# A change to a kernel

A Trainium2 kernel in Tile. Each change is traced through the code before it is run; then its result is given, and at the end why.

## The inputs

From the reference program:

~~~python
kernel_name = 'mk_xattn_ffn_d1_seqx_r4_4ace4d'
~~~

The reference program's inputs, by name, type and shape:

~~~text
x: float32 [32, 100, 256]
ctx_768: float32 [32, 361, 192]
L0_xattn_ln1_g: float32 [256]
L0_xattn_ln1_b: float32 [256]
L0_xattn_ln2_g: float32 [192]
L0_xattn_ln2_b: float32 [192]
L0_xattn_Wq: float32 [256, 256]
L0_xattn_bq: float32 [256]
L0_xattn_Wk: float32 [192, 256]
L0_xattn_bk: float32 [256]
L0_xattn_Wv: float32 [192, 256]
L0_xattn_bv: float32 [256]
L0_xattn_Wo: float32 [256, 256]
L0_xattn_bo: float32 [256]
L0_ffn_ws1: float32 [256, 256]
L0_ffn_bs1: float32 [256]
L0_ffn_ws2: float32 [256, 256]
L0_ffn_bs2: float32 [256]
L0_ffn_We1: float32 [31, 256, 256]
L0_ffn_Be1: float32 [31, 256]
L0_ffn_We2: float32 [31, 256, 256]
L0_ffn_Be2: float32 [31, 256]
L0_ffn_Wr: float32 [256, 31]
L0_ffn_br: float32 [31]
~~~

## The kernel

This version passes the check below. Parts that the changes do not touch are left out, as marked.

~~~python
from contextlib import ExitStack
import concourse.bass as bass
import concourse.tile as tile
from concourse import mybir
from concourse.masks import make_identity, make_upper_triangular
from concourse._compat import with_exitstack
F32 = mybir.dt.float32
BF16 = mybir.dt.bfloat16
I32 = mybir.dt.int32
U32 = mybir.dt.uint32
AF = mybir.ActivationFunctionType
ALU = mybir.AluOpType
AX = mybir.AxisListType
ET = mybir.EngineType
PSUM = bass.MemoryType.PSUM
@with_exitstack
def xattn_ffn(
    ctx: ExitStack,
    tc: tile.TileContext,
    x, ctx_in, ln1_g, ln1_b, ln2_g, ln2_b, Wq, bq, Wk, bk, Wv, bv, Wo, bo,
    ws1, bs1, ws2, bs2, We1, Be1, We2, Be2, Wr, br, out,
):
    nc = tc.nc
    P = 128
    EPS = 1e-5
    B, L1, D1 = x.shape
    L2, D2 = ctx_in.shape[1], ctx_in.shape[2]
    E = Wq.shape[1]
    NE, _, INTER = We1.shape
    NG = NE + 1
    KTOP = 3
    T = B * L1
    NT = T // P
    TPB = 4
    BLOCKS = [range(s, min(s + TPB, NT)) for s in range(0, NT, TPB)]
    C2 = D2 - P
    A2 = C2 + 1
    DA = D2 + 1
    CH = [(s, min(P, L2 - s)) for s in range(0, L2, P)]
    NCH = len(CH)
    GB = 4
    SC = float(E) ** -0.5
    NS = (KTOP * T + (P - 1) * NE) // P
    NONE = float(1 << 20)
    WARM = 12
    CODE, IX, GT, XW = D1, D1 + 1, D1 + 4, D1 + 7
    assert NS <= P and T % P == 0 and NG * TPB == P
    xf = x.rearrange("b l d -> (b l) d")
    of = out.rearrange("b l d -> (b l) d")
    const = ctx.enter_context(tc.tile_pool(name="const", bufs=1))
    ps = ctx.enter_context(tc.tile_pool(name="ps", bufs=4, space=PSUM))
    dram = ctx.enter_context(tc.tile_pool(name="dram", bufs=1, space=bass.MemoryType.DRAM))
    xs_d = dram.tile([NE * T + P, XW], F32, tag="xs_d", name="xs_d")
    y_d = dram.tile([KTOP * T + NS * P, D1], F32, tag="y_d", name="y_d")
    shp = ctx.enter_context(tc.tile_pool(name="shp", bufs=2))
    in_order = ExitStack()
    in_order.enter_context(tc.manual_schedule(engines={ET.PE, ET.DVE, ET.Activation, ET.Pool, ET.SP}))
    pool = nc.gpsimd
    att_ctx = ExitStack()
    att = att_ctx.enter_context(tc.tile_pool(name="att", bufs=1))
    small = att_ctx.enter_context(tc.tile_pool(name="small", bufs=4))
    work = att_ctx.enter_context(tc.tile_pool(name="work", bufs=2))
    def ps_t(name):
        return ps.tile([P, 512], F32, tag="tp", name=name)
    def ps_m(name):
        return ps.tile([P, 512], F32, tag="mm", name=name)
    w2r = const.tile([P, NE, 2 * D1], F32, tag="w2r", name="w2r")
    w2v = We2.rearrange("e (p c) d -> p e (c d)", c=2)
    assert E <= D1 and D1 <= 2 * P
    free_e = [NE]
    def prep_t(n, cols):
        free_e[0] -= 1
        return w2r[:, free_e[0], : n * cols].rearrange("p (n c) -> p n c", n=n)
    def load_w(t_, w, eng):
        rows = w.shape[0]
        n = (rows + P - 1) // P
        if rows % P == 0:
            eng.dma_start(t_, w.rearrange("(c p) e -> p c e", p=P))
        else:
            for c in range(n):
                m = min(P, rows - c * P)
                eng.dma_start(t_[:m, c, :], w[c * P : c * P + m, :])
    ident = const.tile([P, P], F32, tag="ident", name="ident")
# ... lines 84 to 87 left out
    wq_sb, wk_sb, wv_sb, wo_sb = (prep_t(2, E) for _ in range(4))
    load_w(wq_sb, Wq, nc.sync)
    load_w(wk_sb, Wk, nc.sync)
    G1, B1, G2, B2, BQ, BK, BV = range(7)
    for r, v in enumerate((ln1_g, ln1_b, ln2_g, ln2_b, bq, bk, bv)):
        eng = pool if r == BV else nc.sync
        eng.dma_start(vrows[r : r + 1, : v.shape[0]], v[None, :])
    for i in range(WARM):
        nc.tensor.matmul(ps_t(f"warm{i}")[:, :P], ident, ident, start=True, stop=True)
    ZB = 3 * GB - 1
    zring = [att.tile([P, NCH, DA], F32, tag=f"z{q}", name=f"z{q}") for q in range(ZB)]
# ... lines 99 to 101 left out
    def load_ctx(b):
        z = zring[b % ZB]
        full = sum(1 for _, n in CH if n == P)
        nc.sync.dma_start(
            z[:, :full, :D2], ctx_in[b, : full * P, :].rearrange("(c p) d -> p c d", p=P)
        )
        for c in range(full, NCH):
            s, n = CH[c]
            nc.sync.dma_start(z[:n, c, :D2], ctx_in[b, s : s + n, :])
        ztile[b] = z
    xb = [
        const.tile([P, len(tiles), D1], F32, tag=f"x{k}", name=f"x{k}") for k, tiles in enumerate(BLOCKS)
    ]
    def load_x(t, n):
        k, j = divmod(t, TPB)
        nc.sync.dma_start(
            xb[k][:, j : j + n, :], xf[t * P : (t + n) * P, :].rearrange("(t p) d -> p t d", p=P)
        )
# ... lines 120 to 131 left out
    wr_sb = const.tile([P, 2, NE], F32, tag="wr", name="wr")
    br_bc = const.tile([P, NE], F32, tag="br", name="br_bc")
    b1r = const.tile([NG, INTER], F32, tag="b1r", name="b1r")
    b2 = const.tile([P, D1], F32, tag="b2", name="b2")
    ws1_sb = const.tile([P, 2, INTER], F32, tag="ws1", name="ws1_sb")
    ws2_sb = const.tile([P, 2, D1], F32, tag="ws2", name="ws2_sb")
    def load_router():
        nc.sync.dma_start(wr_sb, Wr.rearrange("(p c) e -> p c e", c=2))
        nc.sync.dma_start(br_bc, br[None, :].to_broadcast([P, NE]))
    def load_biases():
        nc.sync.dma_start(b1r[:NE, :], Be1)
        nc.sync.dma_start(b1r[NE:NG, :], bs1[None, :])
        for j in range(TPB):
            nc.sync.dma_start(b2[j * NG : j * NG + NE, :], Be2)
            nc.sync.dma_start(b2[j * NG + NE : (j + 1) * NG, :], bs2[None, :])
    def load_shared():
        nc.sync.dma_start(ws1_sb, ws1.rearrange("(p c) f -> p c f", c=2))
        nc.sync.dma_start(ws2_sb, ws2.rearrange("(p c) d -> p c d", c=2))
    def stats(src, dst, name):
        st = small.tile([P, 6], F32, tag="st", name=f"st_{name}")
        p = src.shape[0]
        nc.vector.bn_stats(st[:p, :], src)
        nc.vector.bn_aggr(dst, st[:p, :])
    GC = GB * NCH
    mhalf = att.tile([P, GC], F32, tag="mhalf", name="mhalf")
    pool.memset(mhalf, -0.5)
    def small_t(n, tag, name, bufs=3):
        return small.tile([P, n], F32, tag=tag, name=f"{tag}_{name}", bufs=bufs)
    def rough(v, n, tag, name):
        y = small_t(n, f"{tag}y", name)
        pool.tensor_tensor(y, v, mhalf[:, :n], ALU.pow)
        return y
    def newton(r, y, v, n, tag, name):
        s = small_t(n, f"{tag}s", name)
        if n == 1:
            nc.vector.tensor_scalar(s, y, y, v, ALU.mult, ALU.mult)
        else:
            nc.vector.tensor_tensor(s, y, y, ALU.mult)
            nc.vector.tensor_tensor(s, s, v, ALU.mult)
        nc.vector.scalar_tensor_tensor(r, s, 3.0, y, ALU.subtract, ALU.mult, reverse0=True)
    def normalise(dst, src, mv, r):
        nc.vector.tensor_scalar(dst, src, mv, r, ALU.subtract, ALU.mult)
    EDGES = [0, 1, 2, 4, 6, *range(8, B, GB), B]
    CG = [range(*e) for e in zip(EDGES, EDGES[1:])]
    CGOF = {b: (g, i) for g, bs in enumerate(CG) for i, b in enumerate(bs)}
    mvc = [att.tile([P, GC, 2], F32, tag=f"mvc{q}", name=f"mvc{q}") for q in range(3)]
# ... lines 178 to 180 left out
    def ctx_stats(b):
        g, i = CGOF[b]
        st = small.tile([P, NCH, 6], F32, tag="stc", name=f"stc_{b}")
        for c, (_, n) in enumerate(CH):
            nc.vector.bn_stats(st[:n, c, :], ztile[b][:n, c, :D2])
        for c, (_, n) in enumerate(CH):
            nc.vector.bn_aggr(mvc[g % 3][:n, i * NCH + c, :], st[:n, c, :])
        if i + 1 == len(CG[g]):
            n = len(CG[g]) * NCH
            vc[g] = small_t(n, f"cv{n}", f"c{g}")
            pool.tensor_scalar(vc[g], mvc[g % 3][:, :n, 1], EPS, 4.0, ALU.add, ALU.mult)
    def ctx_rough(g):
        n = len(CG[g]) * NCH
        yc[g] = rough(vc[g], n, f"c{n}", f"c{g}")
    def ctx_rstd(g):
        n = len(CG[g]) * NCH
        rc[g] = small_t(n, f"cr{n}", f"c{g}")
        newton(rc[g], yc.pop(g), vc.pop(g), n, f"c{n}", f"c{g}")
        bc[g] = small_t(n, f"cb{n}", f"c{g}")
        nc.vector.scalar_tensor_tensor(bc[g], mvc[g % 3][:, :n, 0], -1.0, rc[g], ALU.mult, ALU.mult)
    XEDGES = [0, 2, 4, 6, 8, 12, 16, 20, NT]
    XG = [range(*e) for e in zip(XEDGES, XEDGES[1:])]
    mv1 = att.tile([P, NT, 2], F32, tag="mv1", name="mv1")
    r1 = att.tile([P, NT], F32, tag="r1", name="r1")
    b1x = att.tile([P, NT], F32, tag="b1x", name="b1x")
    yx = {}
    def token_stats(t):
        k, j = divmod(t, TPB)
        stats(xb[k][:, j, :], mv1[:, t, :], f"x{t}")
    def token_rough(g):
        n, ts = len(XG[g]), slice(XG[g][0], XG[g][-1] + 1)
        v = small_t(n, f"xv{n}", f"x{g}", 1)
        pool.tensor_scalar(v, mv1[:, ts, 1], 4.0 * (1.0 + EPS), 4.0 * EPS * EPS, ALU.mult, ALU.add)
        yx[g] = v, rough(v, n, f"x{n}", f"x{g}")
    def token_rstd(g):
        n, ts = len(XG[g]), slice(XG[g][0], XG[g][-1] + 1)
        v, y = yx.pop(g)
        newton(r1[:, ts], y, v, n, f"x{n}", f"x{g}")
        nc.vector.scalar_tensor_tensor(b1x[:, ts], mv1[:, ts, 0], -1.0, r1[:, ts], ALU.mult, ALU.mult)
    vcol = att.tile([P, 2, 8], F32, tag="vcol", name="vcol")
    g1s = att.tile([P, 2], F32, tag="g1s", name="g1s")
    def vectors():
        pt = ps_t("pv")
        for c in range(2):
            nc.tensor.transpose(pt[:, 8 * c : 8 * c + 8], vrows[:8, c * P : (c + 1) * P], ident[:8, :8])
        nc.vector.tensor_copy(vcol.rearrange("p c v -> p (c v)"), pt[:, :16])
        nc.vector.tensor_scalar(g1s, vcol[:, :, G1], SC, None, ALU.mult)
    KD1 = [(c, P) for c in range(D1 // P)]
    KD2 = [(0, P), (1, C2)]
    NEC = E // P
    AUG = [(0, 0, P), (1, P, A2)]
    def transposed(w_sb, kd, dst, name):
        rows = sum(m for _, m in kd)
        for ec in range(NEC):
            pt = ps_t(f"pt_{name}{ec}")
            for c, m in kd:
                nc.tensor.transpose(
                    pt[:, c * P : c * P + m], w_sb[:m, c, ec * P : (ec + 1) * P], ident[:m, :m]
                )
            nc.scalar.copy(dst[:, ec, :rows], pt[:, :rows])
    def bias_cols(w_sb, kd, ln_b, bias, dst, name):
        for ec in range(NEC):
            pb = ps_m(f"{name}{ec}")
            for c, m in kd:
                nc.tensor.matmul(
                    pb[:, :1], w_sb[:m, c, ec * P : (ec + 1) * P], vcol[:m, c, ln_b : ln_b + 1],
                    start=(c == 0), stop=(c == len(kd) - 1),
                )
            nc.vector.tensor_tensor(dst(ec), pb[:, :1], vcol[:, ec, bias : bias + 1], ALU.add)
    wqT, wkT, wvT = (prep_t(NEC, n) for n in (D1, DA, DA))
    bqc = att.tile([P, NEC], F32, tag="bqc", name="bqc")
    m_sb = att.tile([P, 2, DA], F32, tag="m", name="m_sb")
    c_sb = att.tile([P, 2], F32, tag="c", name="c_sb")
    wvo = att.tile([P, 2, D1 + 1], F32, tag="wvo", name="wvo")
    qk = const.tile([P, 2, T], F32, tag="qk", name="qk")
# ... lines 256 to 274 left out
    def fold_values():
        for c, s, m in AUG:
            pw = ps_m(f"pw{c}")
            for ec in range(NEC):
                nc.tensor.matmul(
                    pw[:m, :D1], wvT[:, ec, s : s + m], wo_sb[:, ec, :],
                    start=(ec == 0), stop=(ec == NEC - 1),
                )
            nc.scalar.activation(wvo[:m, c, :D1], pw[:m, :D1], AF.Copy, scale=vcol[:m, c, G2 : G2 + 1])
        nc.vector.tensor_tensor(wvo[C2:A2, 1, :D1], wvo[C2:A2, 1, :D1], bo_t[C2:A2, :], ALU.add)
        nc.vector.memset(wvo[C2:A2, 1, D1 : D1 + 1], 1.0)
    b1c = const.tile([P, 2, NG], F32, tag="b1c", name="b1c")
    def shared_biases():
        for c in range(2):
            pt = ps_t(f"pb{c}")
            nc.tensor.transpose(pt[:, :NG], b1r[:, c::2], ident[:NG, :NG])
            nc.vector.tensor_copy(b1c[:, c, :], pt[:, :NG])
    def iota_t(shape, name, pattern, base=0, mult=0, pool=const):
        t_ = pool.tile(shape, F32, tag=name, name=name)
        nc.gpsimd.iota(
            t_, pattern=pattern, base=base, channel_multiplier=mult, allow_small_or_imprecise_dtypes=True
        )
        return t_
    pool.memset(wvo, 0.0)
    iota_u = const.tile([P, NE], U32, tag="iota_u", name="iota_u")
    pool.iota(iota_u, pattern=[[1, NE]], base=0, channel_multiplier=0)
    iota_p = iota_t([P, 1], "iota_p", [[0, 1]], mult=1)
    codes = iota_t([P, NT], "codes", [[KTOP * P, NT]], mult=KTOP)
    ecap = iota_t([P, NE], "ecap", [[T, NE]])
    tri = prep_t(1, P)[:, 0, :]
    make_upper_triangular(nc, tri, 1.0, diag=False)
    before = const.tile([P, P], BF16, tag="before", name="before")
    pool.tensor_copy(before, tri)
    ones = const.tile([P, P], BF16, tag="ones", name="ones")
    pool.memset(ones, 1.0)
    GM = 4
    iota0 = iota_t([P, NE], "iota0", [[1, NE]])
    dump = iota_t([P, P], "dump", [[P, P]], base=KTOP * T, mult=1)
    transposed(wq_sb, KD1, wqT, "q")
    transposed(wk_sb, KD2, wkT, "k")
    ctx_stats(0)
    ctx_rough(0)
    vectors()
    for t in XG[0]:
        token_stats(t)
    token_rough(0)
    bias_cols(wq_sb, KD1, B1, BQ, lambda ec: bqc[:, ec : ec + 1], "bqc")
    bias_cols(wk_sb, KD2, B2, BK, lambda ec: wkT[:, ec, D2:DA], "bkc")
    ctx_rstd(0)
    token_rstd(0)
    kk = iota_t([P, GM, KTOP], "kk", [[0, GM], [1, KTOP]])
    one, oh, onesf = (
        const.tile([P, n], F32, tag=name, name=name) for name, n in (("one", NE), ("oh", NG), ("onesf", P))
    )
    for t_ in (one, onesf):
        pool.memset(t_, 1.0)
    pool.memset(oh, 0.0)
    mv2 = const.tile([P, NT, 2], F32, tag="mv2", name="mv2")
    r2 = const.tile([P, NT, 3], F32, tag="r2", name="r2")
    def residual_factors(ts):
        pool.tensor_scalar(r2[:, ts, 1], r2[:, ts, 0], 1.0, None, ALU.add)
        pool.tensor_tensor(r2[:, ts, 2], r2[:, ts, 0], mv2[:, ts, 0], ALU.mult)
        pool.tensor_scalar(r2[:, ts, 2], r2[:, ts, 2], -1.0, None, ALU.mult)
    zT, zx = {}, {}
    def token_norm(t):
        k, j = divmod(t, TPB)
        zx[t] = work.tile([P, D1], F32, tag="zx", name=f"zx_{t}")
        nc.scalar.activation(
            zx[t], xb[k][:, j, :], AF.Identity, bias=b1x[:, t : t + 1], scale=r1[:, t : t + 1]
        )
    def token_transpose(t):
        pt = ps_t(f"px_{t}")
        z = zx.pop(t)
        for c in range(2):
            nc.tensor.transpose(pt[:, c * P : (c + 1) * P], z[:, c * P : (c + 1) * P], ident)
        zT[t] = work.tile([P, 2, P], F32, tag="zT", name=f"zT_{t}")
        nc.scalar.copy(zT[t].rearrange("p c q -> p (c q)"), pt[:, : 2 * P])
    def token_project(t):
        z = zT.pop(t)
        pq = ps_m(f"pq_{t}")
        for c, s, m in AUG:
# ... lines 356 to 364 left out
    RING = 6 * P
    cT = att.tile([P, 2, RING], F32, tag="cT", name="cT")
    zTr, att_e, att_eT = {}, {}, {}
    FULL = sum(1 for _, n in CH if n == P)
    def ctx_normalise(b):
        g, i = CGOF[b]
        z = ztile[b]
        for c, (_, n) in enumerate(CH):
            u = i * NCH + c
            zc, rs = z[:n, c, :D2], rc[g][:n, u : u + 1]
            if c == NCH - 1:
                nc.scalar.activation(zc, zc, AF.Identity, bias=bc[g][:n, u : u + 1], scale=rs)
            else:
                normalise(zc, zc, mvc[g % 3][:n, u, 0:1], rs)
    def ctx_transpose(b):
        z = ztile[b]
        z2T = work.tile([P, 2, L2], F32, tag="z2T", name=f"z2T_{b}")
        for a, s, m in AUG:
            pt = ps_t(f"pz_{b}_{a}")
            for c, (ks, n) in enumerate(CH):
                nc.tensor.transpose(pt[:m, ks : ks + n], z[:n, c, s : s + m], ident[:n, :n])
            nc.scalar.copy(z2T[:m, a, :], pt[:m, :L2])
        zTr[b] = z2T
    def scores(b):
        z2T = zTr.pop(b)
        pss = ps_m(f"pss_{b}")
        for a, _, m in AUG:
            nc.tensor.matmul(
                pss[:L1, :L2], qk[:m, a, b * L1 : (b + 1) * L1], z2T[:m, a, :],
                start=(a == 0), stop=(a == 1),
            )
        nm = small.tile([P, 1], F32, tag="nm", name=f"nm_{b}")
        nc.vector.tensor_reduce(nm[:L1, :], pss[:L1, :L2], AX.X, ALU.max, negate=True)
        att_e[b] = pss, nm
    def exponentials(b):
        pss, nm = att_e[b]
        ex = work.tile([P, L2], F32, tag="ex", name=f"ex_{b}")
        nc.scalar.activation(ex[:L1, :], pss[:L1, :L2], AF.Exp, bias=nm[:L1, :])
        att_e[b] = ex
    def exp_transpose(b):
        ex = att_e.pop(b)
        exT = work.tile([P, NCH, L1], F32, tag="exT", name=f"exT_{b}")
# ... lines 407 to 416 left out
    def weighted(b):
        z, exT = ztile.pop(b), att_eT.pop(b)
        for a, s, m in AUG:
# ... lines 420 to 425 left out
            while q < L1:
                col = (b * L1 + q) % RING
                n = min(L1 - q, RING - col)
                nc.scalar.copy(cT[:m, a, col : col + n], pw[:m, q : q + n])
                q += n
    def project_out(t):
        k, j = divmod(t, TPB)
        xt = xb[k][:, j, :]
        po = ps_m(f"po_{t}")
        for a, _, m in AUG:
            nc.tensor.matmul(
                po[:, : D1 + 1], cT[:m, a, t * P % RING : t * P % RING + P], wvo[:m, a, :], start=(a == 0), stop=(a == 1)
            )
        rd = small.tile([P, 1], F32, tag="rd", name=f"rd_{t}")
        nc.vector.reciprocal(rd, po[:, D1 : D1 + 1])
        nc.vector.scalar_tensor_tensor(xt, po[:, :D1], rd, xt, ALU.mult, ALU.add)
        stats(xt, mv2[:, t, :], f"m{t}")
    xT = [qk[:, :, tiles[0] * P : (tiles[0] + len(tiles)) * P] for tiles in BLOCKS]
    gates = const.tile([P, 2, TPB, NG], F32, tag="gates", name="gates")
    nc.gpsimd.memset(gates, 1.0)
    written = {}
    spacer = const.tile([P, 1], F32, tag="spacer", name="spacer")
    def apart():
        nc.gpsimd.memset(spacer, 0.0)
    def scatter(group, dst, index, src):
        ins = nc.gpsimd.indirect_dma_start(
            out=dst, out_offset=bass.IndirectOffsetOnAxis(ap=index, axis=0), in_=src, in_offset=None
        ).ins
        if written.setdefault(group, []):
            tc.declare_no_dep(ins, group=group, reason="each row is written once")
        tc.add_to_no_dep_group(group, ins)
        written[group].append(ins.name)
    none = const.tile([P, XW], F32, tag="none", name="none")
    nc.gpsimd.memset(none, 0.0)
    nc.gpsimd.memset(none[:, CODE : CODE + 1], NONE)
    CLEAR = 4
    xse = xs_d[: NE * T, :].rearrange("(e r) w -> e r w", r=T)[:, :P, :].rearrange("e p w -> p e w")
    def clear(k):
        first_, last_ = k * NE // CLEAR, (k + 1) * NE // CLEAR
        nc.sync.dma_start(
            xse[:, first_:last_, :], none[:, None, :].to_broadcast([P, last_ - first_, XW])
        )
        if k == 0:
            nc.sync.dma_start(xs_d[NE * T :, :], none)
    def reads(group, ins):
        for name in written[group]:
            tc.add_manual_dep(
                ins.ins, name,
                mybir.DependencyInfo(mybir.DependencyClass.Sync, mybir.DependencyReason.DATA),
                reason="reads scattered rows",
            )
    cnt = const.tile([P, NE], F32, tag="cnt", name="cnt")
    eT = const.tile([1, 2 * P], I32, tag="eT", name="eT")
    gT, routing, rows = {}, {}, {}
    gT_done = []
    sums = [iota_t([P, NE], "first", [[T // P, NE]])]
    def tile_of(t):
        k, j = divmod(t, TPB)
        return xb[k][:, j, :], xT[k], slice(j * P, (j + 1) * P)
    def residual(t):
        xt, _, _ = tile_of(t)
        nc.vector.tensor_scalar(xt, xt, r2[:, t, 1:2], r2[:, t, 2:3], ALU.mult, ALU.add)
    EARLY = 2
    v2 = {}
    def route_var(ts):
        v2[ts[0]] = small_t(len(ts), f"mv{len(ts)}", f"m{ts[0]}")
        pool.tensor_scalar(v2[ts[0]], mv2[:, ts[0] : ts[-1] + 1, 1], EPS, 4.0, ALU.add, ALU.mult)
    def route_rough(ts):
        v2[ts[0]] = v2[ts[0]], rough(v2[ts[0]], len(ts), f"m{len(ts)}", f"m{ts[0]}")
    def route_rstd(ts):
        n, t = len(ts), ts[0]
        v, y = v2.pop(t)
        newton(r2[:, t : t + n, 0], y, v, n, f"m{n}", f"m{t}")
    def route_norm(t):
        xt, _, _ = tile_of(t)
        row = rows[t] = work.tile([P, XW], F32, tag="xl", name=f"xl_{t}", bufs=5)
        normalise(row[:, :D1], xt, mv2[:, t, 0:1], r2[:, t, 0:1])
    def route_turn(t):
        _, xk, tok = tile_of(t)
        pt = ps_t(f"pl_{t}")
        for c in range(2):
            nc.tensor.transpose(pt[:, c * P : (c + 1) * P], rows[t][:, c:D1:2], ident)
        nc.scalar.copy(xk[:, :, tok], pt[:, : 2 * P].rearrange("p (c q) -> p c q", c=2))
    def route_logits(t):
        _, xk, tok = tile_of(t)
        pr = routing[t] = ps_m(f"pr_{t}")
        for c in range(2):
            nc.tensor.matmul(pr[:, :NE], xk[:, c, tok], wr_sb[:, c, :], start=(c == 0), stop=(c == 1))
    def route_choice(t):
        pr = routing[t]
        lg = small.tile([P, NE], F32, tag="lg", name=f"lg_{t}")
        nc.vector.tensor_tensor(lg, pr[:, :NE], br_bc, ALU.add)
        m8 = small.tile([P, 8], F32, tag="m8", name=f"m8_{t}")
        nc.vector.max(m8, lg)
        i8 = small.tile([P, 8], U32, tag="i8", name=f"i8_{t}")
        nc.vector.max_index(i8, m8, lg)
        eq = small.tile([P, KTOP, NE], F32, tag="eq3", name=f"eq3_{t}", bufs=4)
        nc.vector.tensor_tensor(
            eq, iota_u[:, None, :].to_broadcast([P, KTOP, NE]),
            i8[:, :KTOP, None].to_broadcast([P, KTOP, NE]),
            ALU.is_equal,
        )
        mk = small.tile([P, NE], BF16, tag="mk", name=f"mk_{t}")
        nc.vector.tensor_reduce(mk, eq.rearrange("p k e -> p e k"), AX.X, ALU.max)
        routing[t] = (mk, eq, lg, m8, i8)
    def route_exp(t):
        mk, eq, lg, m8, i8 = routing[t]
        nm = small.tile([P, 1], F32, tag="nmr", name=f"nmr_{t}")
        nc.scalar.mul(nm, m8[:, 0:1], -1.0)
        er = small.tile([P, NE], F32, tag="er", name=f"er_{t}")
        se = small.tile([P, 1], F32, tag="se", name=f"se_{t}")
        nc.scalar.activation(er, lg, AF.Exp, bias=nm, accum_out=se)
        e3 = small.tile([P, KTOP], F32, tag="e3", name=f"e3_{t}")
        nc.scalar.activation(e3, m8[:, :KTOP], AF.Exp, bias=nm)
        nc.scalar.activation(rows[t][:, IX : IX + KTOP], i8[:, :KTOP], AF.Copy, bias=1.0)
        nc.scalar.copy(rows[t][:, CODE : CODE + 1], codes[:, t : t + 1])
        routing[t] = (mk, eq, er, se, e3)
    def route_gates(t):
        mk, eq, er, se, e3 = routing[t]
        rs = small.tile([P, 1], F32, tag="rs", name=f"rs_{t}")
        nc.vector.reciprocal(rs, se)
        nc.vector.scalar_tensor_tensor(gates[:, t // TPB % 2, t % TPB, :NE], mk, rs, er, ALU.mult, ALU.mult)
        routing[t] = (mk, eq, e3, rs)
    def route_shares(t):
        e3, rs = routing[t][2:]
        nc.scalar.activation(rows[t][:, GT : GT + KTOP], e3, AF.Copy, scale=rs)
    def route_count(t):
        mk, eq = routing.pop(t)[:2]
        pp = ps_m(f"pp_{t}")
        nc.tensor.matmul(pp[:, :NE], onesf, sums[t], start=True, stop=False)
        nc.tensor.matmul(pp[:, :NE], before, mk, start=False, stop=True)
        if t + 1 == NT:
            nc.tensor.matmul(pp[:, 32 : 32 + NE], onesf, sums[t], start=True, stop=False)
            nc.tensor.matmul(pp[:, 32 : 32 + NE], ones, mk, start=False, stop=True)
        else:
            sums.append(const.tile([P, NE], F32, tag="sums", name=f"sums_{t}", bufs=2))
            pool.tensor_tensor(sums[t + 1], sums[t], mk, ALU.add)
        routing[t] = (pp, eq)
    def route_slots(t):
        pp, eq = routing.pop(t)
        nc.vector.tensor_tensor(eq, eq, pp[:, None, :NE].to_broadcast([P, KTOP, NE]), ALU.mult)
        su = routing[t] = small.tile([P, KTOP], U32, tag="su", name=f"su_{t}", bufs=6)
        nc.vector.tensor_reduce(su, eq, AX.X, ALU.max)
        if t + 1 == NT:
            nc.vector.tensor_tensor(cnt, pp[:, 32 : 32 + NE], ecap, ALU.subtract)
    def route_scatter(t):
        su, row = routing.pop(t), rows.pop(t)
        if t // TPB < EARLY:
            residual_factors(slice(t, t + 1))
        for q in range(KTOP):
            apart()
            scatter("xs", xs_d, su[:, q : q + 1], row)
    def early_residual(t):
        xt, _, _ = tile_of(t)
        nc.scalar.activation(xt, xt, AF.Identity, bias=r2[:, t, 2:3], scale=r2[:, t, 1:2])
    def route_transpose(t):
        k, j = divmod(t, TPB)
        if j + 1 == len(BLOCKS[k]):
            pg = ps_t(f"pg_{t}")
            nc.tensor.transpose(pg[:, :P], gates[:, k % 2, :, :].rearrange("p j e -> p (j e)"), ident)
            gT_done.append(k)
            gT[k] = const.tile([P, P], F32, tag=f"gT{k}", name=f"gT_{k}")
            nc.scalar.copy(gT[k], pg[:, :P])
    hs = {}
    phs = {}
    def shared_half(k, f, psum):
        n = len(BLOCKS[k]) * P
        ph = phs[k, f] = psum(f"phs_{k}_{f}")
        for c in range(2):
            nc.tensor.matmul(
                ph[:, :n], ws1_sb[:, c, f::2], xT[k][:, c, :], start=(c == 0), stop=(c == 1)
            )
    def shared_gelu(k):
        n = len(BLOCKS[k]) * P
        h = hs[k] = shp.tile([P, 2, 512], F32, tag="hs", name=f"hs_{k}")
        for f in range(2):
            nc.scalar.activation(
                h[:, f, :n], phs.pop((k, f))[:, :n], AF.Gelu, bias=b1c[:, f, NE : NE + 1]
            )
    def shared_first(k):
        for f in range(2):
            shared_half(k, f, ps_m)
        shared_gelu(k)
    pys = {}
    def shared_bias(t):
        k, j = divmod(t, TPB)
        py = pys[t] = (ps_m if j % 2 else ps_t)(f"pys_{t}")
        js = slice(j * NG, (j + 1) * NG)
        nc.tensor.matmul(py[:, :D1], gT[k][js, :], b2[js, :], start=True, stop=False)
    def shared_mm(t):
        k, j = divmod(t, TPB)
        h, py = hs[k], pys[t]
        for f in range(2):
            nc.tensor.matmul(
                py[:, :D1], h[:, f, j * P : (j + 1) * P], ws2_sb[:, f, :], start=False, stop=(f == 1)
            )
    def shared_add(t):
        xt, _, _ = tile_of(t)
        nc.vector.tensor_tensor(xt, pys.pop(t)[:, :D1], xt, ALU.add)
    def shared_second(k):
        for t in BLOCKS[k]:
            shared_bias(t)
        for t in BLOCKS[k]:
            shared_mm(t)
            shared_add(t)
    def at(t):
        return 1 - (-(t + 1) * P // L1)
    def projected(i):
        return [t for t in range(NT) if t * P // L1 == i]
# ... lines 635 to 642 left out
    AHEAD = ZB - 3
# ... lines 644 to 657 left out
    for i in range(B + 5):
        now, norm, logits, slots = ([t for t in range(NT) if at(t) == i - d] for d in range(4))
# ... lines 660 to 721 left out
        for t in logits:
            route_logits(t)
        for t in projected(i) if i else ():
            token_project(t)
        for t in projected(i + 1):
# ... lines 727 to 733 left out
        if now:
            route_var(now)
        for t in slots if i <= B else ():
            route_transpose(t)
        if i == 1:
# ... lines 739 to 748 left out
        if i == B + 3:
            shared_half(1, 0, ps_m)
    residual_factors(slice(EARLY * TPB, NT))
    shared_gelu(0)
    shared_half(1, 1, ps_m)
    for t in BLOCKS[0]:
        shared_bias(t)
    for t in range(2):
        shared_mm(t)
    shared_gelu(1)
    att_ctx.close()
    sel = ctx.enter_context(tc.tile_pool(name="sel", bufs=1, reuse_waits="tile"))
    def sel_t(shape, name, dt=F32):
        return sel.tile(shape, dt, tag=name, name=name)
    cnt_i = sel_t([P, NE], "cnt_i", I32)
    nc.vector.tensor_scalar(cnt_i, cnt, float(P - 1), None, ALU.add)
    nt_i = sel_t([P, NE], "nt_i", I32)
    nc.vector.tensor_scalar(nt_i, cnt_i, 7, None, ALU.logical_shift_right)
    ntf = sel_t([P, NE], "ntf")
    nc.vector.tensor_copy(ntf, nt_i)
    ends = sel_t([P, NE], "ends")
    nc.vector.tensor_tensor_scan(ends, one, ntf, 0.0, ALU.mult, ALU.add)
    ind = sel_t([P, NE], "ind")
    ei = sel_t([P, 1], "ei")
    st0 = sel_t([P, 1], "st0")
    nc.vector.scalar_tensor_tensor(ind, ends, iota_p, one, ALU.is_le, ALU.mult, accum_out=ei)
    nc.vector.scalar_tensor_tensor(ind, ends, iota_p, ntf, ALU.is_le, ALU.mult, accum_out=st0)
    nn = sel_t([P, 1], "nn")
    nc.vector.scalar_tensor_tensor(ind, iota0, ei, cnt, ALU.is_equal, ALU.mult, accum_out=nn)
    j128 = sel_t([P, 1], "j128")
    nc.vector.tensor_scalar(j128, iota_p, st0, float(P), ALU.subtract, ALU.mult)
    start = sel_t([P, 1], "start")
    nc.vector.scalar_tensor_tensor(start, nn, float(-P), j128, ALU.add, ALU.min)
    nc.vector.tensor_scalar(start, start, 0.0, None, ALU.max)
    both = sel_t([P, 2], "both")
    nc.vector.scalar_tensor_tensor(both[:, 1:2], ei, float(T), start, ALU.mult, ALU.add)
    ec = both[:, 0:1]
    nc.vector.tensor_scalar(ec, ei, float(NE - 1), None, ALU.min)
    off = sel_t([P, 1], "off")
    nc.vector.tensor_tensor(off, j128, start, ALU.subtract)
    diag = sel_t([P, 2 * P], "diag")
    nc.vector.tensor_scalar(diag[:, :P], ident, off, None, ALU.mult)
    ec1 = sel_t([P, 1], "ec1")
    nc.vector.tensor_scalar(ec1, ec, 1.0, None, ALU.add)
    nc.vector.tensor_scalar(diag[:, P:], ident, ec1, None, ALU.mult)
    nc.vector.tensor_scalar(oh[:, :NE], iota0, ec, None, ALU.is_equal)
    p_ec = ps_t("p_ec")
    for c in range(2):
        nc.tensor.transpose(p_ec[:1, c * P : (c + 1) * P], both[:, c : c + 1], ident)
    p_bc = ps_m("p_bc")
    nc.tensor.matmul(p_bc[:, : 2 * P], onesf, diag, start=True, stop=True)
    p_oh = ps_t("p_oh")
    nc.tensor.transpose(p_oh[:NG, :P], oh, ident)
    nc.vector.tensor_copy(eT, p_ec[:1, : 2 * P])
    ohT = sel_t([NG, P], "ohT")
    nc.scalar.copy(ohT, p_oh[:NG, :P])
    ebc = const.tile([P, P], F32, tag="ebc", name="ebc")
    nc.scalar.copy(ebc, p_bc[:, P : 2 * P])
# ... lines 807 to 809 left out
    PACK, BITS = 4, 5
    e4 = sel_t([1, P], "e4")
    nc.vector.tensor_copy(e4, p_ec[:1, :P])
    e4 = e4.rearrange("o (g k) -> o g k", k=PACK)
    ep = sel_t([1, P // PACK], "ep")
    nc.vector.tensor_copy(ep, e4[:, :, 0])
    for k in range(1, PACK):
        nc.vector.scalar_tensor_tensor(ep, e4[:, :, k], float(1 << (BITS * k)), ep, ALU.mult, ALU.add)
    epT = sel_t([1, P // PACK], "epT", I32)
    nc.vector.tensor_copy(epT, ep)
    spare = const.tile([P, P], F32, tag="spare", name="spare")
    nc.vector.tensor_scalar(spare, p_bc[:, :P], iota_p, NONE, ALU.is_gt, ALU.mult)
    tot_i = sel_t([1, 1], "tot_i", I32)
    nc.vector.scalar_tensor_tensor(tot_i, spare[0:1, 0:1], 0.0, ends[0:1, NE - 1 : NE], ALU.mult, ALU.add)
    b1t = const.tile([P, 2, P], F32, tag="b1t", name="b1t")
    for c in range(2):
        pm = ps_m(f"p_b1_{c}")
        nc.tensor.matmul(pm[:, :P], b1r[:, c::2], ohT, start=True, stop=True)
        nc.scalar.copy(b1t[:, c, :], pm[:, :P])
    shared_mm(3)
    for t in range(2, TPB):
        shared_add(t)
    for k in range(gT_done[-1] + 1, len(BLOCKS)):
        route_transpose(BLOCKS[k][-1])
    slot_ctx = ExitStack()
    hpool = slot_ctx.enter_context(tc.tile_pool(name="hpool", bufs=4, reuse_waits="tile"))
    wexp = slot_ctx.enter_context(tc.tile_pool(name="wexp", bufs=8, reuse_waits="tile"))
    w1v = We1.rearrange("e (p c) f -> e p (c f)", c=2)
    w2f = w2r.rearrange("p e q -> p (e q)")
    xg, yrow, gate, w1t, xgT, hT = {}, {}, {}, {}, {}, {}
    CLAMPED = "the numbers are bounded on the chip"
    def numbers(eng, src, first_, n, hi, **kw):
        _, vals = nc.values_load_multi_w_load_instructions(
            src[0:1, first_ : first_ + n], engines=[eng], min_val=0, max_val=hi,
            skip_runtime_bounds_check_because=CLAMPED, **kw,
        )
        return vals
    packed = []
    def fetch(q):
        tiles = range(q * GM, min((q + 1) * GM, NS))
        def rows_of():
            rs = numbers(ET.SP, eT, P + tiles[0], len(tiles), NE * T)
            g = xg[q] = hpool.tile([P, GM, XW], F32, tag="xg", name=f"xg_{q}", bufs=3)
            for j, i in enumerate(tiles):
                reads("xs", nc.sync.dma_start(g[:, j, :], xs_d[bass.ds(rs[j], P), :]))
        def weights():
            es = numbers(ET.SP, eT, tiles[0], len(tiles), NE - 1)
            for j, i in enumerate(tiles):
                w1t[i] = wexp.tile([P, 2 * INTER], F32, tag="w1", name=f"w1_{i}")
                nc.sync.dma_start(w1t[i], w1v[bass.ds(es[j], 1), :, :].rearrange("o p q -> p (o q)"))
        rows_of()
        weights()
    def sort_out(q):
        n = min(GM, NS - q * GM)
        s = slice(q * GM, q * GM + n)
        g = xg[q][:, :n, :]
        eq = hpool.tile([P, GM, KTOP], F32, tag="eq", name=f"eq_{q}", bufs=2)
        nc.vector.tensor_tensor(
            eq[:, :n, :], g[:, :, IX : IX + KTOP], ebc[:, s, None].to_broadcast([P, n, KTOP]), ALU.is_equal
        )
        ge = hpool.tile([P, GM, KTOP], F32, tag="ge", name=f"ge_{q}", bufs=2)
        nc.vector.tensor_tensor(ge[:, :n, :], eq[:, :n, :], g[:, :, GT : GT + KTOP], ALU.mult)
        gate[q] = hpool.tile([P, GM], F32, tag="gate", name=f"gate_{q}")
        nc.vector.tensor_reduce(gate[q][:, :n], ge[:, :n, :], AX.X, ALU.add)
        cd = hpool.tile([P, GM, 1 + KTOP], F32, tag="cd", name=f"cd_{q}", bufs=2)
        nc.vector.tensor_tensor(cd[:, :n, 0], g[:, :, CODE], spare[:, s], ALU.add)
        nc.vector.tensor_tensor(cd[:, :n, 1:], eq[:, :n, :], kk[:, :n, :], ALU.mult)
        yrow[q] = hpool.tile([P, GM], U32, tag="yrow", name=f"yrow_{q}")
        yf = hpool.tile([P, GM], F32, tag="yf", name=f"yf_{q}", bufs=2)
        nc.vector.tensor_reduce(yf[:, :n], cd[:, :n, :], AX.X, ALU.add)
        nc.vector.tensor_tensor(yrow[q][:, :n], yf[:, :n], dump[:, s], ALU.min)
    def turn(i):
        g = xg[i // GM][:, i % GM, :D1]
        pt = ps_t(f"pg_{i}")
        for c in range(2):
            nc.tensor.transpose(pt[:, c * P : (c + 1) * P], g[:, c::2], ident)
        xgT[i] = hpool.tile([P, 2, P], F32, tag="xgT", name=f"xgT_{i}")
        nc.vector.tensor_copy(xgT[i].rearrange("p c s -> p (c s)"), pt[:, : 2 * P])
    def first(i):
        w1, z = w1t.pop(i), xgT.pop(i)
        ph = ps_m(f"ph_{i}")
        w1s = w1.rearrange("p (c f) -> p c f", c=2)
        for f in range(2):
            for c in range(2):
                nc.tensor.matmul(
                    ph[:, f * P : (f + 1) * P], w1s[:, c, f::2], z[:, c, :], start=(c == 0), stop=(c == 1)
                )
        hT[i] = hpool.tile([P, 2, P], F32, tag="hT", name=f"hT_{i}")
        for f in range(2):
            nc.scalar.activation(
                hT[i][:, f, :], ph[:, f * P : (f + 1) * P], AF.Gelu, bias=b1t[:, f, i : i + 1]
            )
    def second(i):
        h = hT.pop(i)
        py = ps_t(f"py_{i}")
        e = ((packed[i // PACK] >> (BITS * (i % PACK))) & ((1 << BITS) - 1)).with_bounds(min_val=0, max_val=NE - 1)
        ga, yr = (v[i // GM][:, i % GM : i % GM + 1] for v in (gate, yrow))
        for f in range(2):
            nc.tensor.matmul(
                py[:, :D1], h[:, f, :], w2f[:, bass.ds(e * (2 * D1) + f * D1, D1)],
                start=(f == 0), stop=(f == 1),
            )
        ys = hpool.tile([P, D1], F32, tag="ys", name=f"ys_{i}", bufs=4)
        if i % 2:
            nc.scalar.activation(ys, py[:, :D1], AF.Copy, scale=ga)
        else:
            nc.vector.tensor_scalar(ys, py[:, :D1], ga, None, ALU.mult)
        apart()
        scatter("y", y_d, yr, ys)
    NU = 92
    FIRST, SECOND = 2, 4
    def run(first_, last_):
        qs = range(first_ // GM, (last_ + GM - 1) // GM)
        for i in range(first_, last_ + SECOND):
            q = i // GM
            if i % GM == 0 and q + 2 in qs:
                fetch(q + 2)
            if i == first_ + 3:
                sort_out(q)
            if i % GM == 3 and q + 1 in qs:
                sort_out(q + 1)
            if first_ == 0 and i % GM == 1 and q + EARLY * TPB < NT:
                residual(q + EARLY * TPB)
            if i < last_:
                turn(i)
            if first_ <= i - FIRST < last_:
                first(i - FIRST)
            if first_ <= i - SECOND:
                second(i - SECOND)
    def registers():
        packed.extend(
            numbers(ET.PE, epT, 0, (NS + PACK - 1) // PACK, (1 << (PACK * BITS)) - 1, bass_reorder=False)
        )
        return nc.values_load_multi_w_load_instructions(
            tot_i, min_val=0, max_val=NS, skip_runtime_bounds_check_because=CLAMPED, bass_reorder=False
        )[1][0]
    fetch(0)
    fetch(1)
    shared_second(1)
    total = registers()
    run(0, NU)
    in_order.close()
    with tc.If(total > NU):
        fetch(NU // GM)
        fetch(NU // GM + 1)
        run(NU, NS)
    yv = y_d[: KTOP * T, :].rearrange("(t p k) d -> t p (k d)", p=P, k=KTOP)
    slot_ctx.close()
    ypool = ctx.enter_context(tc.tile_pool(name="ypool", bufs=5, reuse_waits="tile"))
    y3s = {}
    def collect(k):
        y3 = y3s[k] = ypool.tile([P, TPB, KTOP, D1], F32, tag="y3", name=f"y3_{k}")
        for j, t in enumerate(BLOCKS[k]):
            reads("y", nc.sync.dma_start(y3[:, j, :, :].rearrange("p k d -> p (k d)"), yv[t]))
    def total_of(k):
        y3 = y3s.pop(k)
        n, width = len(BLOCKS[k]), TPB if k < len(BLOCKS) - 2 else TPB // 2
        for j in range(0, n, width):
            js = slice(j, min(j + width, n))
            xt = xb[k][:, js, :]
            nc.vector.tensor_tensor(y3[:, js, 0, :], y3[:, js, 0, :], y3[:, js, 1, :], ALU.add)
            nc.vector.tensor_tensor(xt, xt, y3[:, js, 2, :], ALU.add)
            nc.vector.tensor_tensor(xt, xt, y3[:, js, 0, :], ALU.add)
    def store(k):
        tiles = BLOCKS[k]
        n = len(tiles) * P
        eng = pool if k < len(BLOCKS) - 2 else nc.scalar
        eng.dma_start(
            of[tiles[0] * P : tiles[0] * P + n, :].rearrange("(t p) d -> p t d", p=P), xb[k]
        )
    for k in range(5):
        collect(k)
    TAIL = "f2 f3 e2 t0 s0 f4 t1 s1 e3 t2 s2 f5 t3 s3 e4 f6 t4 s4 t5 e5 s5 e6 t6 s6"
    what = {"f": shared_first, "e": shared_second, "t": total_of, "s": store}
    with tc.manual_schedule(engines={ET.PE, ET.DVE, ET.Activation, ET.Pool}):
        for step in TAIL.split():
            k = int(step[1:])
            what[step[0]](k)
            if step[0] == "t" and k + 5 < len(BLOCKS):
                collect(k + 5)
_INS = [
    "x", "ctx_768",
    "L0_xattn_ln1_g", "L0_xattn_ln1_b", "L0_xattn_ln2_g", "L0_xattn_ln2_b",
    "L0_xattn_Wq", "L0_xattn_bq", "L0_xattn_Wk", "L0_xattn_bk",
    "L0_xattn_Wv", "L0_xattn_bv", "L0_xattn_Wo", "L0_xattn_bo",
    "L0_ffn_ws1", "L0_ffn_bs1", "L0_ffn_ws2", "L0_ffn_bs2",
    "L0_ffn_We1", "L0_ffn_Be1", "L0_ffn_We2", "L0_ffn_Be2", "L0_ffn_Wr", "L0_ffn_br",
]
_OUTS = [((32, 100, 256), "float32")]
def kernel(**inputs):
# ... lines 1000 to 1003 left out
    from concourse.bass_utils import run_bass_kernel_spmd as _run
    nc = _bacc.Bacc("TRN2", target_bir_lowering=False, num_devices=1)
    arrays, args = {}, []
    for name in _INS:
        a = _np.ascontiguousarray(inputs[name])
        arrays[f"in_{name}_dram"] = a
        args.append(nc.dram_tensor(f"in_{name}_dram", a.shape, _mybir.dt.from_np(a.dtype), kind="ExternalInput").ap())
    for i, (shape, dtype) in enumerate(_OUTS):
        dt = _mybir.dt.from_np(_np.dtype(dtype))
        args.append(nc.dram_tensor(f"out_{i}_dram", shape, dt, kind="ExternalOutput").ap())
    with _tile.TileContext(nc) as tc:
        xattn_ffn(tc, *args)
    r = _run(nc, [arrays], core_ids=[0])
    got = tuple(r.results[0][f"out_{i}_dram"] for i in range(len(_OUTS)))
    return got[0]
~~~

## The check

Each version is built for the chip and then run in the instruction-level simulator with its race detector on. The run must end, and the outputs must be finite and agree with the reference within bounds. A version can fail by a data race, a semaphore race, a deadlock, NaN or inf, wrong values, a read of memory that it has not written, or a refusal by the build. The simulator fills memory that was never written with NaN and refuses most reads of bytes that still belong to an earlier tile. Tile gives a tile its slot at its first write; tiles of one tag take their slots in the order in which the code first writes them, while other ready work may be reordered; a deadlock over slots is found when the kernel is built.

## Change 1, to the kernel above

~~~diff
--- before.py
+++ after.py
@@ -41,6 +41,7 @@
     GB = 4
     SC = float(E) ** -0.5
     NS = (KTOP * T + (P - 1) * NE) // P
+    NU, NA, EB = 92, 40, 3
     NONE = float(1 << 20)
     WARM = 12
     CODE, IX, GT, XW = D1, D1 + 1, D1 + 4, D1 + 7
@@ -309,6 +310,8 @@
     pool.memset(ones, 1.0)
     GM = 4
     iota0 = iota_t([P, NE], "iota0", [[1, NE]])
+    iota1 = iota_t([P, NE], "iota1", [[1, NE]], base=NE)
+    item = iota_t([P, 1], "item", [[0, 1]], mult=P)
     dump = iota_t([P, P], "dump", [[P, P]], base=KTOP * T, mult=1)
     transposed(wq_sb, KD1, wqT, "q")
     transposed(wk_sb, KD2, wkT, "k")
@@ -324,7 +327,7 @@
     token_rstd(0)
     kk = iota_t([P, GM, KTOP], "kk", [[0, GM], [1, KTOP]])
     one, oh, onesf = (
-        const.tile([P, n], F32, tag=name, name=name) for name, n in (("one", NE), ("oh", NG), ("onesf", P))
+        const.tile([P, n], F32, tag=name, name=name) for name, n in (("one", 2 * NE), ("oh", NG), ("onesf", P))
     )
     for t_ in (one, onesf):
         pool.memset(t_, 1.0)
@@ -467,14 +470,15 @@
         )
         if k == 0:
             nc.sync.dma_start(xs_d[NE * T :, :], none)
-    def reads(group, ins):
-        for name in written[group]:
+    def reads(group, ins, names=None):
+        for name in names or written[group]:
             tc.add_manual_dep(
                 ins.ins, name,
                 mybir.DependencyInfo(mybir.DependencyClass.Sync, mybir.DependencyReason.DATA),
                 reason="reads scattered rows",
             )
-    cnt = const.tile([P, NE], F32, tag="cnt", name="cnt")
+    upto = const.tile([P, 2 * NE], F32, tag="upto", name="upto")
+    cnt = upto[:, NE:]
     eT = const.tile([1, 2 * P], I32, tag="eT", name="eT")
     gT, routing, rows = {}, {}, {}
     gT_done = []
@@ -558,6 +562,8 @@
             nc.tensor.matmul(pp[:, 32 : 32 + NE], onesf, sums[t], start=True, stop=False)
             nc.tensor.matmul(pp[:, 32 : 32 + NE], ones, mk, start=False, stop=True)
         else:
+            if t == EB * TPB:
+                nc.tensor.matmul(pp[:, 32 : 32 + NE], onesf, sums[t], start=True, stop=True)
             sums.append(const.tile([P, NE], F32, tag="sums", name=f"sums_{t}", bufs=2))
             pool.tensor_tensor(sums[t + 1], sums[t], mk, ALU.add)
         routing[t] = (pp, eq)
@@ -566,8 +572,9 @@
         nc.vector.tensor_tensor(eq, eq, pp[:, None, :NE].to_broadcast([P, KTOP, NE]), ALU.mult)
         su = routing[t] = small.tile([P, KTOP], U32, tag="su", name=f"su_{t}", bufs=6)
         nc.vector.tensor_reduce(su, eq, AX.X, ALU.max)
-        if t + 1 == NT:
-            nc.vector.tensor_tensor(cnt, pp[:, 32 : 32 + NE], ecap, ALU.subtract)
+        if t == EB * TPB or t + 1 == NT:
+            dst = upto[:, :NE] if t + 1 < NT else cnt
+            nc.vector.tensor_tensor(dst, pp[:, 32 : 32 + NE], ecap, ALU.subtract)
     def route_scatter(t):
         su, row = routing.pop(t), rows.pop(t)
         if t // TPB < EARLY:
@@ -760,32 +767,34 @@
     sel = ctx.enter_context(tc.tile_pool(name="sel", bufs=1, reuse_waits="tile"))
     def sel_t(shape, name, dt=F32):
         return sel.tile(shape, dt, tag=name, name=name)
-    cnt_i = sel_t([P, NE], "cnt_i", I32)
-    nc.vector.tensor_scalar(cnt_i, cnt, float(P - 1), None, ALU.add)
-    nt_i = sel_t([P, NE], "nt_i", I32)
-    nc.vector.tensor_scalar(nt_i, cnt_i, 7, None, ALU.logical_shift_right)
-    ntf = sel_t([P, NE], "ntf")
+    nt_i = sel_t([P, 2 * NE], "nt_i", I32)
+    nc.vector.tensor_scalar(nt_i, upto, float(P - 1), None, ALU.add)
+    nc.vector.tensor_scalar(nt_i, nt_i, -P, None, ALU.bitwise_and)
+    ntf = sel_t([P, 2 * NE], "ntf")
     nc.vector.tensor_copy(ntf, nt_i)
-    ends = sel_t([P, NE], "ends")
+    nc.vector.tensor_tensor(ntf[:, NE:], ntf[:, NE:], ntf[:, :NE], ALU.subtract)
+    ends = sel_t([P, 2 * NE], "ends")
     nc.vector.tensor_tensor_scan(ends, one, ntf, 0.0, ALU.mult, ALU.add)
-    ind = sel_t([P, NE], "ind")
+    ind = sel_t([P, 2 * NE], "ind")
+    vi, st0, fw, nn = (sel_t([P, 1], n) for n in ("vi", "st0", "fw", "nn"))
+    nc.vector.scalar_tensor_tensor(ind, ends, item, one, ALU.is_le, ALU.mult, accum_out=vi)
+    nc.vector.scalar_tensor_tensor(ind, ends, item, ntf, ALU.is_le, ALU.mult, accum_out=st0)
     ei = sel_t([P, 1], "ei")
-    st0 = sel_t([P, 1], "st0")
-    nc.vector.scalar_tensor_tensor(ind, ends, iota_p, one, ALU.is_le, ALU.mult, accum_out=ei)
-    nc.vector.scalar_tensor_tensor(ind, ends, iota_p, ntf, ALU.is_le, ALU.mult, accum_out=st0)
-    nn = sel_t([P, 1], "nn")
-    nc.vector.scalar_tensor_tensor(ind, iota0, ei, cnt, ALU.is_equal, ALU.mult, accum_out=nn)
-    j128 = sel_t([P, 1], "j128")
-    nc.vector.tensor_scalar(j128, iota_p, st0, float(P), ALU.subtract, ALU.mult)
+    nc.vector.tensor_scalar(ei, vi, float(NE), float(-NE), ALU.is_ge, ALU.mult)
+    nc.vector.tensor_tensor(ei, ei, vi, ALU.add)
+    nc.vector.scalar_tensor_tensor(ind[:, :NE], iota1, vi, ntf[:, :NE], ALU.is_equal, ALU.mult, accum_out=fw)
+    nc.vector.scalar_tensor_tensor(ind[:, :NE], iota0, ei, cnt, ALU.is_equal, ALU.mult, accum_out=nn)
+    base = sel_t([P, 1], "base")
+    nc.vector.tensor_scalar(base, item, st0, fw, ALU.subtract, ALU.add)
     start = sel_t([P, 1], "start")
-    nc.vector.scalar_tensor_tensor(start, nn, float(-P), j128, ALU.add, ALU.min)
+    nc.vector.scalar_tensor_tensor(start, nn, float(-P), base, ALU.add, ALU.min)
     nc.vector.tensor_scalar(start, start, 0.0, None, ALU.max)
     both = sel_t([P, 2], "both")
     nc.vector.scalar_tensor_tensor(both[:, 1:2], ei, float(T), start, ALU.mult, ALU.add)
     ec = both[:, 0:1]
     nc.vector.tensor_scalar(ec, ei, float(NE - 1), None, ALU.min)
     off = sel_t([P, 1], "off")
-    nc.vector.tensor_tensor(off, j128, start, ALU.subtract)
+    nc.vector.tensor_tensor(off, base, start, ALU.subtract)
     diag = sel_t([P, 2 * P], "diag")
     nc.vector.tensor_scalar(diag[:, :P], ident, off, None, ALU.mult)
     ec1 = sel_t([P, 1], "ec1")
@@ -819,8 +828,12 @@
     nc.vector.tensor_copy(epT, ep)
     spare = const.tile([P, P], F32, tag="spare", name="spare")
     nc.vector.tensor_scalar(spare, p_bc[:, :P], iota_p, NONE, ALU.is_gt, ALU.mult)
+    tot = sel_t([1, 1], "tot")
+    nc.vector.scalar_tensor_tensor(
+        tot, ends[0:1, NE - 1 : NE], float((NU - NA) * P), ends[0:1, 2 * NE - 1 :], ALU.add, ALU.max
+    )
     tot_i = sel_t([1, 1], "tot_i", I32)
-    nc.vector.scalar_tensor_tensor(tot_i, spare[0:1, 0:1], 0.0, ends[0:1, NE - 1 : NE], ALU.mult, ALU.add)
+    nc.vector.scalar_tensor_tensor(tot_i, spare[0:1, 0:1], 0.0, tot, ALU.mult, ALU.add)
     b1t = const.tile([P, 2, P], F32, tag="b1t", name="b1t")
     for c in range(2):
         pm = ps_m(f"p_b1_{c}")
@@ -831,7 +844,11 @@
         shared_add(t)
     for k in range(gT_done[-1] + 1, len(BLOCKS)):
         route_transpose(BLOCKS[k][-1])
+    early = ctx.enter_context(tc.tile_pool(name="early", bufs=1, reuse_waits="tile"))
+    ysum = [early.tile([P, TPB, D1], F32, tag=f"ysum{k}", name=f"ysum{k}") for k in range(EB)]
+    yv = y_d[: KTOP * T, :].rearrange("(t p k) d -> t p (k d)", p=P, k=KTOP)
     slot_ctx = ExitStack()
+    slots = slot_ctx.enter_context(tc.tile_pool(name="slots", bufs=3, reuse_waits="tile"))
     hpool = slot_ctx.enter_context(tc.tile_pool(name="hpool", bufs=4, reuse_waits="tile"))
     wexp = slot_ctx.enter_context(tc.tile_pool(name="wexp", bufs=8, reuse_waits="tile"))
     w1v = We1.rearrange("e (p c) f -> e p (c f)", c=2)
@@ -916,7 +933,18 @@
             nc.vector.tensor_scalar(ys, py[:, :D1], ga, None, ALU.mult)
         apart()
         scatter("y", y_d, yr, ys)
-    NU = 92
+    ye, done = {}, []
+    def results(t, pool_, names=None):
+        y3 = ye[t] = pool_.tile([P, KTOP, D1], F32, tag="ye", name=f"ye_{t}")
+        ins = nc.sync.dma_start(y3.rearrange("p k d -> p (k d)"), yv[t])
+        reads("y", ins, names)
+        return ins
+    def sum_up(t):
+        k, j = divmod(t, TPB)
+        y3 = ye.pop(t)
+        nc.vector.tensor_tensor(y3[:, 0, :], y3[:, 0, :], y3[:, 1, :], ALU.add)
+        nc.vector.tensor_tensor(ysum[k][:, j, :], y3[:, 0, :], y3[:, 2, :], ALU.add)
+    READ, EVERY, LAG = NA + 7, 2, 4
     FIRST, SECOND = 2, 4
     def run(first_, last_):
         qs = range(first_ // GM, (last_ + GM - 1) // GM)
@@ -930,18 +958,28 @@
                 sort_out(q + 1)
             if first_ == 0 and i % GM == 1 and q + EARLY * TPB < NT:
                 residual(q + EARLY * TPB)
+            if first_ == 0:
+                t, r = divmod(i - READ, EVERY)
+                if r == 0 and 0 <= t < EB * TPB:
+                    ins = results(t, slots, done).ins
+                    tc.add_to_no_dep_group("y", ins)
+                t, r = divmod(i - READ - LAG, EVERY)
+                if r == 0 and 0 <= t < EB * TPB:
+                    sum_up(t)
             if i < last_:
                 turn(i)
             if first_ <= i - FIRST < last_:
                 first(i - FIRST)
             if first_ <= i - SECOND:
                 second(i - SECOND)
+                if i - SECOND == NA - 1:
+                    done.extend(written["y"])
     def registers():
         packed.extend(
             numbers(ET.PE, epT, 0, (NS + PACK - 1) // PACK, (1 << (PACK * BITS)) - 1, bass_reorder=False)
         )
         return nc.values_load_multi_w_load_instructions(
-            tot_i, min_val=0, max_val=NS, skip_runtime_bounds_check_because=CLAMPED, bass_reorder=False
+            tot_i, min_val=0, max_val=2 * P * P, skip_runtime_bounds_check_because=CLAMPED, bass_reorder=False
         )[1][0]
     fetch(0)
     fetch(1)
@@ -949,19 +987,25 @@
     total = registers()
     run(0, NU)
     in_order.close()
-    with tc.If(total > NU):
+    with tc.If(total > NU * P):
         fetch(NU // GM)
         fetch(NU // GM + 1)
         run(NU, NS)
-    yv = y_d[: KTOP * T, :].rearrange("(t p k) d -> t p (k d)", p=P, k=KTOP)
+        for t in range(EB * TPB):
+            results(t, slots)
+            sum_up(t)
     slot_ctx.close()
-    ypool = ctx.enter_context(tc.tile_pool(name="ypool", bufs=5, reuse_waits="tile"))
+    ypool = ctx.enter_context(tc.tile_pool(name="ypool", bufs=4, reuse_waits="tile"))
     y3s = {}
     def collect(k):
         y3 = y3s[k] = ypool.tile([P, TPB, KTOP, D1], F32, tag="y3", name=f"y3_{k}")
         for j, t in enumerate(BLOCKS[k]):
             reads("y", nc.sync.dma_start(y3[:, j, :, :].rearrange("p k d -> p (k d)"), yv[t]))
     def total_of(k):
+        if k < EB:
+            xt = xb[k]
+            nc.vector.tensor_tensor(xt, xt, ysum[k], ALU.add)
+            return
         y3 = y3s.pop(k)
         n, width = len(BLOCKS[k]), TPB if k < len(BLOCKS) - 2 else TPB // 2
         for j in range(0, n, width):
@@ -977,16 +1021,13 @@
         eng.dma_start(
             of[tiles[0] * P : tiles[0] * P + n, :].rearrange("(t p) d -> p t d", p=P), xb[k]
         )
-    for k in range(5):
+    for k in range(EB, len(BLOCKS)):
         collect(k)
-    TAIL = "f2 f3 e2 t0 s0 f4 t1 s1 e3 t2 s2 f5 t3 s3 e4 f6 t4 s4 t5 e5 s5 e6 t6 s6"
+    TAIL = "t0 s0 t1 s1 f2 f3 t2 e2 s2 f4 e3 t3 s3 f5 e4 t4 s4 f6 e5 e6 t5 s5 t6 s6"
     what = {"f": shared_first, "e": shared_second, "t": total_of, "s": store}
     with tc.manual_schedule(engines={ET.PE, ET.DVE, ET.Activation, ET.Pool}):
         for step in TAIL.split():
-            k = int(step[1:])
-            what[step[0]](k)
-            if step[0] == "t" and k + 5 < len(BLOCKS):
-                collect(k + 5)
+            what[step[0]](int(step[1:]))
 _INS = [
     "x", "ctx_768",
     "L0_xattn_ln1_g", "L0_xattn_ln1_b", "L0_xattn_ln2_g", "L0_xattn_ln2_b",
~~~

### Trace

1. Hunks in order.
 - `NU, NA, EB = 92, 40, 3` is new.
 - `iota1`, `item` are added and `one` doubles to 2·NE.
 - `reads` takes `names`; `upto` [P, 2·NE] holds early and total counts.
 - `route_count` adds a matmul at t = 12 into `pp[:, 32:63]`; `route_slots` copies it out.
 - The slot table is rebuilt in rows rather than slots, early part first.
 - `tot_i` becomes a maximum of two numbers, in rows.
 - Pools `early` (3 × 4 KiB) and `slots` (3 × 3 KiB) appear; `ypool` falls to 4 bufs.
 - `results` reads `y_d` and `sum_up` adds what it read during the main run, and the reads join the no-dep group "y".
 - The branch re-reads 12 tiles; `total_of`, the collects and `TAIL` change.

2. Sizes. `NG * TPB == P` gives NG = 32 and NE = 31. T = 3200, NT = 25. NS = (9600 + 127·31)//128 = 105. The early part is EB·TPB = 12 tiles, 1536 tokens, 4608 assignments, exactly 36 × 128.

3. Does the early count hold the right number? `sums[0]` is 25·e on 128 partitions, so `onesf` times it is 3200·e, equal to `ecap`. `sums[12]` holds tiles 0 to 11. `dst = upto[:, :NE]` at t = 12 subtracts `ecap`. At t = 24 `cnt` is filled. Both halves are written before `nt_i` reads `upto`. The added matmul starts after the `before` group has stopped; the PSUM page of the Trainium skill says a `first_mm` clears bits, not data, so columns 0 to 30 keep their sums.

4. Slot table. `nt_i` rounds each count up by +127 and `& -128`; both operands are int32 where the bits are masked, and -128 as a raw pattern is the right mask. `ntf[:, NE:]` becomes total minus early, so the scan over 62 entries ends at the same total as before. First phase: vi = e, ei = e, fw = 0, base = item − st0. Second phase: vi = 31 + e, ei = e, fw = the early rows of e, so base continues where the first phase ended. Past the end: vi = 62, ei = 31, nn = 0, start = 0, row 31·3200, the `none` rows of `xs_d`, as the old table gave. Each slot covers its rows once, since `off = base - start` removes the clamp overlap. `one` is 62 wide, matching the scan.

5. Space. `hpool` and `wexp` together hold about 41.8 KB per partition (xg 12,624; w1 16,384; xgT, hT, ys 4,096 each; small tiles). With `slots` 9,216 and `early` 12,288 that is about 63.3 KB, against 61,440 for the old `ypool` of 5 × 12,288. Afterwards 12,288 + 49,152 = 61,440. The peak grows by roughly 2 KB plus small constants; the full total is not formed here.

6. Can the SP queue deadlock? At i = 47, `results(0, slots, done)` waits for scatters of slots 0 to 39. `done.extend` ran at i = 43, so the list is not empty. Those scatters need fetches for slots below 40, already issued. `ye` has 3 slots: read t comes at 47 + 2t and `sum_up(t)` at 51 + 2t; read 3 at i = 53 needs sum 0 from i = 51. Last read is at i = 69 and last sum at i = 73, inside the run to 95. No cycle is found.

7. Tail. Collects 3 to 6 fill the 4 `ypool` slots. `TAIL` runs f2, f3, e2, f4, e3, f5, e4, f6, e5, e6, so two `hs` buffers suffice. Blocks 0 to 2 use `ysum`, and each block receives both its sums before its store.

8. Do the first 40 slots cover the rows that the early reads take? The `done` list names scatters of slots 0 to NA − 1 = 39. Early tiles need the sum over experts of ceil(early_e / 128) slots, at least 36. Only 4 slots, 512 rows, are left for padding over 31 experts, about 16 rows each. Mean early load is 148.6 rows: an expert between 129 and 256 takes two slots, and 31 such take 62. With loads spread widely the mean padding is about half a slot per active expert, giving about 51. NU = 92 against 75 full slots leaves room for about 17 slots of padding in total, which fits about 31 active experts and not a concentration on a few. The input distribution itself is not printed.

9. What happens when the early part exceeds 40? `tot` is the larger of early + 52·128 and the total, so `tc.If(total > NU * P)` is taken and `results(t, slots)` repeats with all scatters named. The final `ysum` is therefore repaired. The branch does not undo the reads of the main run: `results(t, slots, done)` runs unconditionally at i = 47 onwards.

10. Are those reads ordered with later scatters? `tc.add_to_no_dep_group("y", ins)` puts each read in the group, and `scatter` calls `tc.declare_no_dep(ins, group=group, ...)`, whose reason is that each row is written once. A scatter of slot 43 or later therefore holds no wait on the read, and the read holds named waits only on slots 0 to 39. The scatter goes from the Pool queue and the read from SP; the DMA page states that nothing orders DMAs across engines except completion semaphores. If slots 43 to about 50 hold early tokens, the read of tile t and the scatter touch the same rows of `y_d` with nothing between them. Even a read that comes first meets rows never written, NaN in `y_d`.

11. Weighing. Table, PSUM, queue and tail close. The remaining fault rests on NA = 40 being too small for 12 tiles: likely by the arithmetic of step 8, though the data could be kinder. If it occurs, an unordered read and write on the same `y_d` rows are expected as the first report, with NaN from unwritten rows as the next candidate. Should 40 be enough, the riskiest access is the same read, closed by the manual dependencies in `done`. The forecast is a data race on `y_d`.

Verdict before the run: it fails with a data race (chance of passing: 40 in 100).

### Result

The version failed with a data race.

~~~text
RaceCondition: Single-core race (core 0)
READ(y_d_64) without proper synchronization with prior op WRITE(y_d_64) that updates DMASW0_49 to 256, but this READ only waited on DMASW0_49 >= 240. Both are SDMA packets (numbered per (queue, engine) ring, over the whole run, in the order their producers registered them): prior is packet #120 on SWDGE queue 0 (qPoolDynamic) engine 0; current is packets on HWDGE queue of SP (qSPDynamicHW) engines 0,1,2,3,4,5,6,7,8,9,10,11,12,13,14,15 (#247 on engine 0): different DMA queues, and nothing but a waited semaphore orders packets across queues. Remedy: wait the earlier DMA's semaphore before issuin [cut]
Prior Instruction I-6148 :  PL DMACopy wait:S[DVE_49]>=1044 out=[dt.float32@y_d_64_set:[[256, 23040], [1, 256]]] in=[dt.float32@ys_44_6143_set:[[256, 128], [1, 256]], dt.uint32@yrow_11_5935_set:[[4, 128], [1, 1]], R[Pool_last_index_6146]] queue=qPoolDynamic mode=Copy oob_is_err=True cce_op=AluOpType.bypass single_packet=False ant_dge_precooked=False  update:S[DMASW0_49]+=16
Current Instruction I-6073 :  SP DMACopy wait:S[DMASW0_49]>=240 out=[dt.float32@ye_0_6072_set:[[768, 128], [1, 768]]] in=[dt.float32@y_d_64_set:[[768, 128], [1, 768]]] queue=qSPDynamicHW mode=Copy oob_is_err=True cce_op=AluOpType.bypass single_packet=False ant_dge_precooked=True  update:S[DMAHW7_49]+=16
~~~

## Trying a fix

Steps 8 to 10 found it: ye_0's read I-6073 waits for DMASW0_49 >= 240, while ys_44's scatter I-6148 raises it to 256, beyond `NA = 40`. To hold for any routing, a repair that keeps the early reads must cover floor((4608 + 127·31)/128) = 66 early slots and still finish every sum.

~~~diff
--- before.py
+++ after.py
@@ -42,5 +42,5 @@
     SC = float(E) ** -0.5
     NS = (KTOP * T + (P - 1) * NE) // P
-    NU, NA, EB = 92, 40, 3
+    NU, NA, EB = 92, 66, 3
     NONE = float(1 << 20)
     WARM = 12
@@ -945,5 +945,5 @@
         nc.vector.tensor_tensor(y3[:, 0, :], y3[:, 0, :], y3[:, 1, :], ALU.add)
         nc.vector.tensor_tensor(ysum[k][:, j, :], y3[:, 0, :], y3[:, 2, :], ALU.add)
-    READ, EVERY, LAG = NA + 7, 2, 4
+    READ, EVERY, LAG = NA + 4, 2, 4
     FIRST, SECOND = 2, 4
     def run(first_, last_):
@@ -987,4 +987,5 @@
     total = registers()
     run(0, NU)
+    sum_up(EB * TPB - 1)
     in_order.close()
     with tc.If(total > NU * P):
~~~

Slots 0 to 65 hold every early row whatever the loads, and `done` fills at i = 69. Reads run from 70 to 92, sums from 74 to 94, and the added line takes the twelfth. `LAG` stays 4, so no sum precedes a read queued behind a weight fetch that needs it; three `ye` slots suffice. Space is unchanged. A semaphore fault among the uncounted scatters, hidden so far, remains possible, but the `ys` ring orders them. A pass is likelier than not. Chance of passing: 80 in 100.

The patched version passed the check.

The pass confirms that waiting for slots 0 to 65 orders the reads for these inputs; the patched version was not run on a chip. By the bound of 66 it cures the fault for any routing. The reads begin at i = 70, not 47. The 66 slots are the bound for every routing; these inputs may need fewer. Neither the moved `READ` nor the added `sum_up` was tested alone. By the code, the branch's reread of early tiles is now redundant; removing it was not tried.

## Why change 1 failed

The deciding rule, from the DMA page of the Trainium skill, is that nothing orders DMAs on different queues except a completion semaphore that is waited for. Before the change, `collect` read `y_d` only after every scatter had been traced, and `reads` waited for each name in `written["y"]`.

On a chip the read is unordered too. By the code, however, more than 40 early slots makes `total > NU * P`, and the branch rereads every early tile after all scatters and rewrites `ysum`, so the output is repaired (not run).

The trace in hindsight. The forecast was right, by the right cause. Step 10 decided it, resting on step 8's count: 36 full slots plus about half a slot for each of 31 experts gives about 51, above 40. Step 10's range of slots 43 to about 50 includes the reported one. Step 8 estimated the load from unprinted inputs; the result likely settles that slot 44 holds rows of tile 0. Step 9's claim that the branch repairs `ysum` was not tested by the failing run, and NaN was not reported. The patched version keeps the same read and group, with `NA` at 66, the first read at `NA + 4` and the last sum after the run.

To carry over. When a read is moved ahead of scatters and exempted from automatic dependencies, count the slots that can hold its rows, padding per expert included, against the number of scatters it waits for. A later branch that redoes the result does not order the early read.
